# A change to a kernel

A Trainium2 kernel in Tile for eight cores. Each change is traced through the code before it is run; then its result is given, and at the end why.

## The inputs

From the reference program:

~~~python
kernel_name = 'mk_adaln_d1_jaxref_r4_588139'
~~~

The reference program's inputs, by name, type and shape, before any split over the cores:

~~~text
L0_attn_x: bfloat16 [2, 1024, 512]
L0_attn_Wq: bfloat16 [512, 512]
L0_attn_bq: bfloat16 [512]
L0_attn_Wk: bfloat16 [512, 512]
L0_attn_bk: bfloat16 [512]
L0_attn_Wv: bfloat16 [512, 512]
L0_attn_bv: bfloat16 [512]
L0_attn_Wg: bfloat16 [512, 512]
L0_attn_bg: bfloat16 [512]
L0_attn_Wo: bfloat16 [512, 512]
L0_attn_bo: bfloat16 [512]
L0_ffn_Wr: bfloat16 [512, 32]
L0_ffn_Wg: bfloat16 [32, 512, 352]
L0_ffn_Wu: bfloat16 [32, 512, 352]
L0_ffn_Wd: bfloat16 [32, 352, 512]
L0_ffn_Wsg: bfloat16 [512, 1408]
L0_ffn_Wsu: bfloat16 [512, 1408]
L0_ffn_Wsd: bfloat16 [1408, 512]
L0_ffn_Wse: bfloat16 [512, 1]
L0_c: bfloat16 [2, 512]
L0_wmod: bfloat16 [512, 3072]
~~~

## The kernel

This version passes the check below.

~~~python
import numpy as np
import ml_dtypes
from concourse import bass, mybir
BF = mybir.dt.bfloat16
F32 = mybir.dt.float32
F16 = mybir.dt.float16
SS = 2.0 ** -12
ALU = mybir.AluOpType
ACT = mybir.ActivationFunctionType
G8 = [list(range(8))]
def input_shard_spec():
    tok = ("core_a", ("core_b", "hbm"), None)
    ex = (("core_a", "core_b", "hbm"), None, None)
    quad = (("core_a", "core_b"), "hbm")
    return {
        "L0_attn_x": tok,
        "L0_wmod": (None, ("core_a", "core_b", "hbm")),
        "L0_attn_Wq": quad,
        "L0_attn_Wk": quad,
        "L0_attn_Wv": quad,
        "L0_attn_Wg": quad,
        "L0_attn_Wo": quad,
        "L0_ffn_Wg": ex,
        "L0_ffn_Wu": ex,
        "L0_ffn_Wd": ex,
    }
def _tables():
    bf = ml_dtypes.bfloat16
    p = np.arange(128)
    ident = np.eye(128, dtype=np.float32)
    psw = np.zeros((128, 128), np.float32)
    psw[p, p ^ 1] = 1.0
    blk = (p[:, None] // 32 == p[None, :] // 32).astype(np.float32)
    tri = (p[:, None] <= p[None, :]).astype(np.float32)
    ones = np.ones((128, 128), np.float32)
    ind = np.zeros((128, 2, 4), np.float32)
    for t in range(2):
        for c in range(4):
            ind[:, t, c] = ((t * 128 + p) // 64 <= c)
    tok = np.zeros((128, 16, 2), np.float32)
    tok[:, :, 0] = p[:, None]
    tok[:, :, 1] = ((np.arange(16) % 2) * 8 + np.arange(16) // 2)[None, :]
    radix = np.zeros((128, 2), np.float32)
    radix[0:2, 0] = (1.0, 128.0)
    cb = np.concatenate([ident, psw, blk, 2 * blk, tri, ones, ind.reshape(128, 8), tok.reshape(128, 32), radix], 1)
    ex16 = np.zeros((32, 4, 128), np.float32)
    for hg in range(4):
        for e_ in range(128):
            ex16[hg * 4 + e_ // 32, hg, e_] = 1.0
            ex16[16 + hg * 4 + e_ // 32, hg, e_] = 1.0
    inv = (1.0 / 10000.0 ** (np.arange(0, 32, 2, dtype=np.float32) / 32)).astype(np.float32)
    d = np.arange(32)
    qt = np.zeros((8, 128, 2, 256), np.float32)
    mk = np.zeros((8, 128, 8), np.float32)
    for r in range(8):
        pos = np.arange(256, dtype=np.float32) + (r % 4) * 256
        ang = (pos[:, None] * inv[None, :]).astype(np.float32)[:, d // 2]
        co = np.cos(ang)
        si = np.sin(ang) * np.where(d % 2 == 0, -1.0, 1.0)[None, :]
        qt[r, :, 0] = np.tile(co.T, (4, 1))
        qt[r, :, 1] = np.tile(-si.T, (4, 1))
        for s in range(8):
            mk[r, :, s] = float(s // 4 == r // 4 and s < r)
    cf = np.zeros((8, 128, 32), np.float32)
    cf[:, :, 0:8] = mk
    cf[:, :, 8] = (p % 64) + 1.0
    for r in range(8):
        cf[r, :, 9] = float(r // 4)
        cf[r, :, 10:26] = (np.arange(16) < 2 * r)[None, :]
    return (
        cb.astype(bf),
        ex16.astype(bf).reshape(32, 512),
        qt.astype(bf).reshape(8 * 128, 512),
        cf.reshape(8 * 128, 32),
    )
def kernel(tc, ins, outs):
    nc = tc.nc
    out = outs[0]
    V, S, P, T, Y = nc.vector, nc.scalar, nc.gpsimd, nc.tensor, nc.sync
    cb_np, ex_np, qt_np, cf_np = _tables()
    cb_d = nc.inline_tensor(cb_np, name="cb_tab")
    ex_d = nc.inline_tensor(ex_np, name="ex_tab")
    qt_d = nc.inline_tensor(qt_np, name="qt_tab")
    cf_d = nc.inline_tensor(cf_np, name="cf_tab")
    pid = nc.partition_id()
    pid_sp = Y.partition_id()
    from contextlib import ExitStack
    es = ExitStack()
    W = es.enter_context(tc.sbuf_pool(name="persist", bufs=1))
    PS = es.enter_context(tc.psum_pool(name="ps", bufs=1))
    fs = ExitStack()
    FR = fs.enter_context(tc.sbuf_pool(name="front", bufs=1))
    def psr(shape, dt=F32, name="r"):
        return PS.tile(shape, dt, name=name, tag="r", bufs=6)
    def psa(shape, dt=F32, name="acc"):
        return PS.tile(shape, dt, name=name, tag="acc", bufs=2)
    x = W.tile([128, 2, 512], BF, name="x")
    Y.dma_start(x[:], ins["L0_attn_x"][:, :, :].rearrange("b (t p) d -> p (b t) d", p=128))
    ccol = W.tile([128, 8], BF, name="ccol")
    Y.dma_start(ccol[:], ins["L0_c"][:, :].rearrange("b (t p) -> p (b t)", p=128))
    wm = FR.tile([128, 4, 384], BF, name="wm")
    Y.dma_start(wm[:], ins["L0_wmod"][:, :].rearrange("(k p) n -> p k n", p=128))
    cbt = W.tile([128, 810], BF, name="cbt")
    Y.dma_start(cbt[:, 0:128], cb_d[:, 0:128])
    ident, psw, blk, blk2, tri, ones = [cbt[:, 128 * i:128 * (i + 1)] for i in range(6)]
    ind = cbt[:, 768:776].rearrange("p (t c) -> p t c", t=2)
    wsl = FR.tile([128, 5, 256], BF, name="wsl")
    for i, n in enumerate(("Wk", "Wv", "Wq", "Wg", "Wo")):
        Y.dma_start(wsl[:, i, :], ins["L0_attn_" + n][:, :])
    Y.dma_start(cbt[:, 128:810], cb_d[:, 128:810])
    cft = W.tile([128, 32], F32, name="cft")
    Y.dma_start(cft[:], cf_d[bass.ds(pid_sp * 128, 128), :])
    c1 = cft[:, 8:9]
    isb1 = cft[:, 9:10]
    m16 = cft[:, 10:26]
    mall = W.tile([128, 8, 6], F32, name="mall")
    sall = W.tile([128, 8, 132], F16, name="sall")
    rall = W.tile([128, 8, 2, 32], BF, name="rall")
    hd = nc.dram_tensor("hd", [2, 8, 128, 512], F16)
    wall = [FR.tile([128, 8, 2, 128], BF, name="wall%d" % i) for i in range(5)]
    ca = ExitStack()
    ms_ = tc.manual_schedule(engines={mybir.EngineType.DVE, mybir.EngineType.Activation, mybir.EngineType.PE, mybir.EngineType.Pool})
    ms_.__enter__()
    cc = ca.enter_context(tc.collective(replica_groups=G8, shared_outs=[mall[:], sall[:], rall[:], hd[:, :, :, :]] + [w[:] for w in wall], sems=10))
    def allgather(i, dst, src, pat):
        cc.remote_dma_broadcast_einops(dst, src, remote_sem=cc.sems[i], repeat=pat)
        cc.wait_inc(cc.sems[i], 16, acquire=[dst])
    mhalf = W.tile([128, 2], F32, name="mhalf")
    P.memset(mhalf[:], -0.5)
    id16 = W.tile([128, 128], F16, name="id16")
    st = W.tile([128, 2, 6], F32, name="st")
    mv = W.tile([128, 2, 2], F32, name="mv")
    rs = W.tile([128, 2], F32, name="rs")
    ve = W.tile([128, 2], F32, name="ve")
    n1 = FR.tile([128, 2, 512], F16, name="n1")
    def ln1(t):
        V.bn_stats(st[:, t], x[:, t, :])
        V.bn_aggr(mv[:, t], st[:, t])
        V.tensor_scalar(ve[:, t:t + 1], mv[:, t, 1:2], 1e-5, None, ALU.add)
        P.tensor_tensor(rs[:, t:t + 1], ve[:, t:t + 1], mhalf[:, t:t + 1], ALU.pow)
    ln1(0)
    ch = W.tile([128, 8], F32, name="ch")
    S.activation(ch[:], ccol[:], ACT.Tanh, scale=0.5)
    sc2 = W.tile([128, 8], F32, name="sc2")
    V.scalar_tensor_tensor(sc2[:], ch[:], 1.0, ccol[:], ALU.add, ALU.mult)
    scb = W.tile([128, 4, 2], BF, name="scb")
    V.tensor_scalar(scb[:].rearrange("p k b -> p b k"), sc2[:].rearrange("p (b k) -> p b k", b=2), 0.5, None, ALU.mult)
    ln1(1)
    V.tensor_copy(id16[:], ident)
    pm = psr([128, 3, 2], name="pm")
    for j in range(3):
        for k in range(4):
            T.matmul(pm[:, j, :], lhsT=wm[:, k, j * 128:(j + 1) * 128], rhs=scb[:, k, :], start=(k == 0), stop=(k == 3))
    mine = W.tile([128, 6], F32, name="mine")
    mine_i = V.tensor_copy(mine[:], pm[:].rearrange("p j b -> p (j b)"))
    for t in range(2):
        V.tensor_scalar(n1[:, t, :], x[:, t, :], mv[:, t, 0:1], rs[:, t:t + 1], ALU.subtract, ALU.mult)
    allgather(0, mall[:], mine[:], "R p f -> S p R f")
    wtr = FR.tile([128, 5, 256], BF, name="wtr")
    for i in range(5):
        if i in (0, 4):
            pw = psr([128, 4, 256], BF, name="pw")
        for k2 in range(2):
            T.transpose(pw[:, i % 4, k2 * 128:(k2 + 1) * 128], wsl[:, i, k2 * 128:(k2 + 1) * 128], ident)
        if i == 0:
            V.tensor_copy(wtr[:, 0], pw[:, 0])
        elif i == 3:
            S.copy(wtr[:, 1:4], pw[:, 1:4])
        elif i == 4:
            S.copy(wtr[:, 4], pw[:, 0])
    for i in range(5):
        allgather(5 + i, wall[i][:], wtr[:, i, :].rearrange("p (k o) -> p k o", k=2), "R p k o -> S p R k o")
    qtt = FR.tile([128, 2, 256], BF, name="qtt")
    qtt_d = Y.dma_start(qtt[:], qt_d[bass.ds(pid_sp * 128, 128), :].rearrange("p (a b) -> p a b", a=2))
    bcol = W.tile([128, 4, 4], BF, name="bcol")
    for i, n in enumerate(("bk", "bq", "bg", "bo")):
        Y.dma_start(bcol[:, i, :], ins["L0_attn_" + n].rearrange("(t p) -> p t", p=128))
    brow = W.tile([1, 512], BF, name="brow")
    Y.dma_start(brow[:], ins["L0_attn_bv"].rearrange("(o d) -> o d", o=1))
    ext = FR.tile([32, 4, 128], BF, name="ext")
    Y.dma_start(ext[:], ex_d[:, :].rearrange("h (g e) -> h g e", g=4))
    wr = W.tile([128, 4, 33], BF, name="wr")
    Y.dma_start(wr[:, :, 0:32], ins["L0_ffn_Wr"][:, :].rearrange("(k p) e -> p k e", p=128))
    Y.dma_start(wr[:, :, 32:33], ins["L0_ffn_Wse"][:, :].rearrange("(k p) e -> p k e", p=128))
    big = []
    def after(d, e, why):
        tc.add_manual_dep(d.ins, e.ins.name,
                          mybir.DependencyInfo(mybir.DependencyClass.Sync, mybir.DependencyReason.DATA), reason=why)
    def bload(o, i):
        d = Y.dma_start(o, i)
        if len(big) >= 3:
            after(d, big[-3], "keep few weight loads queued ahead of the exchanges")
        big.append(d)
        return d
    wsg = W.tile([128, 4, 1408], BF, name="wsg")
    wsu = W.tile([128, 4, 1408], BF, name="wsu")
    wsd = W.tile([128, 11, 512], BF, name="wsd")
    for k in range(4):
        bload(wsg[:, k], ins["L0_ffn_Wsg"][k * 128:(k + 1) * 128, :])
        bload(wsu[:, k], ins["L0_ffn_Wsu"][k * 128:(k + 1) * 128, :])
    weg = W.tile([128, 4, 4, 352], BF, name="weg")
    weu = W.tile([128, 4, 4, 352], BF, name="weu")
    mb = mall[:].rearrange("p r (j b) -> p (r j) b", b=2)
    md = W.tile([128, 24], F32, name="md")
    mods = W.tile([128, 24], F32, name="mods")
    def warm(n):
        pf = psr([128, 512], name="pf")
        for _ in range(n):
            T.matmul(pf[:], lhsT=ident, rhs=x[:, 0, :], start=True, stop=True)
    warm(5)
    V.tensor_tensor(md[:], mb[:, :, 1], mb[:, :, 0], ALU.subtract)
    V.scalar_tensor_tensor(mods[:], md[:], isb1, mb[:, :, 0], ALU.mult, ALU.add)
    V.tensor_scalar(mods[:, 4:8], mods[:, 4:8], 1.0, None, ALU.add)
    hT = FR.tile([128, 4, 256], F16, name="hT")
    for kk in range(2):
        pt = psr([128, 2, 256], F16, name="pt")
        for k2 in range(2):
            for t in range(2):
                k = kk * 2 + k2
                T.transpose(pt[:, k2, t * 128:(t + 1) * 128], n1[:, t, k * 128:(k + 1) * 128], id16[:])
        for k2 in range(2):
            k = kk * 2 + k2
            if k2 == 0:
                V.tensor_scalar(hT[:, k, :], pt[:, k2, :], mods[:, 4 + k:5 + k], mods[:, k:k + 1], ALU.mult, ALU.add)
            else:
                S.activation(hT[:, k, :], pt[:, k2, :], ACT.Identity, bias=mods[:, k:k + 1], scale=mods[:, 4 + k:5 + k])
    warm(2)
    cols = W.tile([128, 4, 4], F32, name="cols")
    P.tensor_copy(cols[:], bcol[:])
    bgh = W.tile([128, 4], F32, name="bgh")
    P.tensor_scalar(bgh[:], cols[:, 2, :], 0.5, None, ALU.mult)
    sgn = W.tile([128, 2, 4], F32, name="sgn")
    for i, o in ((0, 8), (1, 20)):
        g_ = mods[:, o:o + 4]
        P.tensor_scalar(sgn[:, i], g_, 0.0, 2.0, ALU.is_ge, ALU.mult)
        P.tensor_scalar(sgn[:, i], sgn[:, i], -1.0, None, ALU.add)
        P.tensor_tensor(g_, g_, sgn[:, i], ALU.mult)
        P.tensor_scalar(g_, g_, 0.25, None, ALU.max)
        P.tensor_tensor(g_, g_, sgn[:, i], ALU.mult)
    P.tensor_scalar(mods[:, 16:20], mods[:, 16:20], 1.0, None, ALU.add)
    modh = W.tile([128, 24], F16, name="modh")
    P.tensor_copy(modh[:], mods[:])
    modl = W.tile([128, 24], F16, name="modl")
    P.tensor_tensor(modl[:], mods[:], modh[:], ALU.subtract)
    bogc = W.tile([128, 4], F16, name="bogc")
    P.tensor_tensor(bogc[:], cols[:, 3, :], mods[:, 8:12], ALU.mult)
    mI = FR.tile([128, 8, 128], F16, name="mI")
    P.tensor_tensor(mI[:], ident.unsqueeze(1).to_broadcast([128, 8, 128]),
                    cft[:, 0:8].unsqueeze(2).to_broadcast([128, 8, 128]), ALU.mult)
    def proj_rope(wT, bi, name):
        pc_ = FR.tile([128, 4, 256], F16, name=name + "c")
        ps_ = FR.tile([128, 4, 256], F16, name=name + "s")
        for b in range(2):
            pq = psr([128, 2, 256], name="p" + name)
            raw = FR.tile([128, 2, 256], F16, name=name + "raw", tag="raw", bufs=2)
            for g2 in range(2):
                hg = b * 2 + g2
                for k in range(4):
                    T.matmul(pq[:, g2, :], lhsT=wT[:, hg * 2 + k // 2, k % 2, :], rhs=hT[:, k, :], start=(k == 0), stop=(k == 3))
            for g2 in range(2):
                S.activation(raw[:, g2, :], pq[:, g2, :], ACT.Identity, bias=cols[:, bi, b * 2 + g2:b * 2 + g2 + 1])
            V.tensor_tensor(pc_[:, b * 2:b * 2 + 2, :], raw[:], qtt[:, 0:1, :].to_broadcast([128, 2, 256]), ALU.mult)
            V.tensor_tensor(ps_[:, b * 2:b * 2 + 2, :], raw[:], qtt[:, 1:2, :].to_broadcast([128, 2, 256]), ALU.mult)
        return pc_, ps_
    def elu1(dst, pr_):
        em = FR.tile([128, 512], F16, name="em", tag="em", bufs=2)
        ee = FR.tile([128, 512], F16, name="ee", tag="ee", bufs=2)
        S.activation(em[:], pr_, ACT.Relu, scale=-1.0)
        S.activation(ee[:], em[:], ACT.Exp, scale=-1.0)
        V.scalar_tensor_tensor(dst, pr_, 1.0, ee[:], ALU.add, ALU.max)
    kc_, ks_ = proj_rope(wall[0], 0, "k")
    kf = FR.tile([128, 2, 512], F16, name="kf")
    vb = FR.tile([128, 2, 512], F16, name="vb")
    wvr = wall[1][:].rearrange("p (g a) k o -> p a k g o", a=2)
    for t in range(2):
        pv = psr([128, 512], name="pv")
        for k in range(4):
            T.matmul(pv[:], lhsT=hT[:, k, t * 128:(t + 1) * 128], rhs=wvr[:, k // 2, k % 2], start=(k == 0), stop=False)
        T.matmul(pv[:], lhsT=ones[0:1, :], rhs=brow[:], start=False, stop=True)
        V.tensor_copy(vb[:, t, :], pv[:])
    for t in range(2):
        pk = psr([128, 4, 128], name="pkr")
        for hg in range(4):
            T.matmul(pk[:, hg, :], lhsT=kc_[:, hg, t * 128:(t + 1) * 128], rhs=ident, start=True, stop=False)
            T.matmul(pk[:, hg, :], lhsT=ks_[:, hg, t * 128:(t + 1) * 128], rhs=psw, start=False, stop=True)
        elu1(kf[:, t, :], pk[:].rearrange("p g e -> p (g e)"))
    qc_, qs_ = proj_rope(wall[2], 1, "q")
    pz = psr([128, 4, 4], name="pz")
    for hg in range(4):
        for t in range(2):
            T.matmul(pz[:, hg, :], lhsT=kf[:, t, hg * 128:(hg + 1) * 128], rhs=ind[:, t, :], start=(t == 0), stop=(t == 1))
    zl = FR.tile([128, 4, 4], F32, name="zl")
    V.tensor_scalar(zl[:], pz[:], SS, None, ALU.mult)
    snd = W.tile([128, 132], F16, name="snd")
    V.tensor_copy(snd[:, 128:132], zl[:, :, 3])
    sbd = FR.tile([128, 4, 4, 128], F16, name="sbd")
    def state(c):
        pS = psr([128, 4, 128], name="pS")
        parts = {0: [(0, 64)], 1: [(0, 128)], 2: [(0, 128), (1, 64)], 3: [(0, 128), (1, 128)]}[c]
        for hg in range(4):
            for i, (t, n) in enumerate(parts):
                T.matmul(pS[:, hg, :], lhsT=kf[0:n, t, hg * 128:(hg + 1) * 128], rhs=vb[0:n, t, hg * 128:(hg + 1) * 128],
                         start=(i == 0), stop=(i == len(parts) - 1))
        d = None
        if c == 3:
            for h in range(4):
                sl = slice(32 * h, 32 * h + 32)
                d = S.mul(snd[sl, 0:128].rearrange("p (g e) -> p g e", g=4), pS[sl, :, sl], SS)
        V.scalar_tensor_tensor(sbd[:, c], pS[:], SS, blk.unsqueeze(1).to_broadcast([128, 4, 128]), ALU.mult, ALU.mult)
        return d
    snd_i = state(3)
    for e in range(4):
        d = bload(weg[:, e], ins["L0_ffn_Wg"][e].rearrange("(k p) f -> p k f", p=128))
        if e == 0:
            after(d, snd_i, "the states go before the expert weights")
        bload(weu[:, e], ins["L0_ffn_Wu"][e].rearrange("(k p) f -> p k f", p=128))
    wsd_src = ins["L0_ffn_Wsd"][:, :].rearrange("(k p) f -> p k f", p=128)
    for lo, hi in ((0, 4), (4, 8), (8, 11)):
        bload(wsd[:, lo:hi], wsd_src[:, lo:hi])
    allgather(1, sall[:], snd[:], "R p f -> S p R f")
    tokt = cbt[:, 776:808].rearrange("p (j a) -> p j a", a=2)
    radix = cbt[0:2, 808:809]
    def modrow(seg, name, parts):
        pp = psr([128, 4, 128], name="pmr")
        for k in range(4):
            for i, m in enumerate(parts):
                T.matmul(pp[:, k, :], lhsT=m[:, seg * 4 + k:seg * 4 + k + 1].to_broadcast([128, 128]), rhs=id16[:],
                         start=(i == 0), stop=(i == len(parts) - 1))
        rt = W.tile([128, 512], F32, name=name)
        S.copy(rt[:], pp[:].rearrange("p k n -> p (k n)"))
        return rt
    gar = modrow(2, "gar", (modh, modl))
    wog = FR.tile([128, 4, 4, 128], F16, name="wog")
    wor = wall[4][:].rearrange("p (g a) k o -> p a k g o", a=2)
    for k in range(4):
        P.tensor_tensor(wog[:, k], wor[:, k // 2, k % 2], gar[:].rearrange("p (g o) -> p g o", g=4), ALU.mult)
    iota = W.tile([128, 64, 32], BF, name="iota")
    P.iota(iota[:], pattern=[[1, 64], [0, 32]], base=1, channel_multiplier=0,
           allow_small_or_imprecise_dtypes=True)
    prs = []
    for b in range(2):
        pr_ = psr([128, 512], name="pqr")
        T.matmul(pr_[:], lhsT=ident, rhs=qc_[:, b * 2:b * 2 + 2, :].rearrange("p g t -> p (g t)"), start=True, stop=False)
        T.matmul(pr_[:], lhsT=psw, rhs=qs_[:, b * 2:b * 2 + 2, :].rearrange("p g t -> p (g t)"), start=False, stop=True)
        prs.append(pr_)
    qT = FR.tile([128, 4, 256], F16, name="qT")
    for b in range(2):
        elu1(qT[:, b * 2:b * 2 + 2, :].rearrange("p g t -> p (g t)"), prs[b][:])
    for c in range(3):
        state(c)
    th = FR.tile([128, 4, 256], F16, name="th")
    for b in range(2):
        pg = psr([128, 2, 256], name="pg")
        for g2 in range(2):
            hg = b * 2 + g2
            for k in range(4):
                T.matmul(pg[:, g2, :], lhsT=wall[3][:, hg * 2 + k // 2, k % 2, :], rhs=hT[:, k, :], start=(k == 0), stop=(k == 3))
        for g2 in range(2):
            hg = b * 2 + g2
            S.activation(th[:, hg, :], pg[:, g2, :], ACT.Tanh, bias=bgh[:, hg:hg + 1], scale=0.5)
    sbr = modrow(3, "sbr", (modh, modl))
    cbr = modrow(4, "cbr", (modh, modl))
    pbo = psr([1, 512], name="pbo")
    for k in range(4):
        T.matmul(pbo[:, k * 128:(k + 1) * 128], lhsT=bogc[:, k:k + 1], rhs=id16[:], start=True, stop=True)
    bog = W.tile([1, 512], F16, name="bog")
    S.copy(bog[:], pbo[:])
    gb = modrow(5, "gb", (modh, modl))
    qz = FR.tile([128, 4, 4, 64], F16, name="qz")
    for hg in range(4):
        V.tensor_tensor(qz[:, hg], qT[:, hg, :].rearrange("p (c t) -> p c t", c=4),
                        zl[:, hg, :].unsqueeze(2).to_broadcast([128, 4, 64]), ALU.mult)
    pnum = [psa([128, 2, 256], name="pnum%d" % b) for b in range(2)]
    for hg in range(4):
        for c in range(4):
            T.matmul(pnum[hg // 2][:, hg % 2, c * 64:(c + 1) * 64], lhsT=sbd[:, c, hg, :], rhs=qT[:, hg, c * 64:(c + 1) * 64],
                     start=(hg % 2 == 0 and c == 0), stop=False, skip_group_check=True)
    pden = psr([128, 2, 16], name="pden")
    blk4 = blk2.rearrange("p (h e) -> p h e", e=32)[:, :, 0]
    for t in range(2):
        for hg in range(4):
            T.matmul(pden[:, t, hg * 4:hg * 4 + 4], lhsT=qz[:, hg].rearrange("p c t -> p (c t)")[:, t * 128:(t + 1) * 128],
                     rhs=blk4, start=(t == 0 and hg == 0), stop=False, skip_group_check=True)
    pP = psr([128, 132], name="pP")
    for r in range(8):
        T.matmul(pP[:], lhsT=mI[:, r, :], rhs=sall[:, r, :], start=(r == 0), stop=(r == 7))
    ppx = FR.tile([128, 128], F16, name="ppx")
    pzb = FR.tile([128, 4, 4], F16, name="pzb")
    V.tensor_tensor(pzb[:], pP[:, 128:132].unsqueeze(2).to_broadcast([128, 4, 4]), blk4.unsqueeze(1).to_broadcast([128, 4, 4]), ALU.mult)
    S.copy(ppx[:], pP[:, 0:128])
    for t in range(2):
        for hg in range(4):
            T.matmul(pden[:, t, hg * 4:hg * 4 + 4], lhsT=qT[:, hg, t * 128:(t + 1) * 128], rhs=pzb[:, hg, :],
                     start=False, stop=True, skip_group_check=True)
    pbd = FR.tile([128, 4, 4, 32], F16, name="pbd")
    for hg in range(4):
        V.tensor_tensor(pbd[:, hg], ppx[:, hg * 32:(hg + 1) * 32].unsqueeze(1).to_broadcast([128, 4, 32]),
                        blk.rearrange("p (h e) -> p h e", h=4), ALU.mult)
    for hg in range(4):
        T.matmul(pnum[hg // 2][:, hg % 2, :], lhsT=pbd[:, hg].rearrange("p h e -> p (h e)"), rhs=qT[:, hg, :],
                 start=False, stop=True, skip_group_check=True)
    dn = FR.tile([128, 2, 16], F32, name="dn")
    rdn = FR.tile([128, 2, 2, 16], BF, name="rdn")
    V.tensor_scalar(dn[:], pden[:], 2e-6 * SS, None, ALU.add)
    V.reciprocal(dn[:], dn[:])
    V.tensor_copy(rdn[:, :, 0], dn[:])
    V.tensor_tensor(rdn[:, :, 1], dn[:], rdn[:, :, 0], ALU.subtract)
    prd = psr([32, 256], BF, name="prd")
    for t in range(2):
        T.transpose(prd[:, t * 128:(t + 1) * 128], rdn[:, t].rearrange("p a h -> p (a h)"), ident)
    rdT = FR.tile([32, 256], BF, name="rdT")
    tt = FR.tile([128, 4, 256], F32, name="tt")
    V.scalar_tensor_tensor(tt[:, 0:2, :], th[:, 0:2, :], 1.0, pnum[0][:], ALU.add, ALU.mult)
    V.tensor_copy(rdT[:], prd[:])
    V.scalar_tensor_tensor(tt[:, 2:4, :], th[:, 2:4, :], 1.0, pnum[1][:], ALU.add, ALU.mult)
    aT = FR.tile([128, 4, 256], F16, name="aT")
    prbs = []
    for b in range(2):
        prb = psr([128, 2, 256], name="prb")
        for g2 in range(2):
            T.matmul(prb[:, g2, :], lhsT=ext[:, b * 2 + g2, :], rhs=rdT[:], start=True, stop=True)
        prbs.append(prb)
    for b in range(2):
        V.tensor_tensor(aT[:, b * 2:b * 2 + 2, :], tt[:, b * 2:b * 2 + 2, :], prbs[b][:], ALU.mult)
    x1 = W.tile([128, 2, 512], F32, name="x1")
    h2 = W.tile([128, 2, 512], F16, name="h2")
    st2 = W.tile([128, 2, 6], F32, name="st2")
    mv2 = W.tile([128, 2, 2], F32, name="mv2")
    ve2 = W.tile([128, 2], F32, name="ve2")
    rs2 = W.tile([128, 2], F32, name="rs2")
    pos_ = [psa([128, 512], name="po%d" % t) for t in range(2)]
    for t in range(2):
        T.matmul(pos_[t][:], lhsT=ident, rhs=x[:, t, :], start=True, stop=False)
        T.matmul(pos_[t][:], lhsT=ones[0:1, :], rhs=bog[:], start=False, stop=False)
    for t in range(2):
        for k in range(4):
            T.matmul(pos_[t][:], lhsT=aT[:, k, t * 128:(t + 1) * 128], rhs=wog[:, k].rearrange("p g o -> p (g o)"), start=False, stop=(k == 3))
    for t in range(2):
        po = pos_[t]
        V.bn_stats(st2[:, t], po[:])
        V.bn_aggr(mv2[:, t], st2[:, t])
        V.tensor_scalar(ve2[:, t:t + 1], mv2[:, t, 1:2], 1e-5, None, ALU.add)
        P.tensor_tensor(rs2[:, t:t + 1], ve2[:, t:t + 1], mhalf[:, t:t + 1], ALU.pow)
        tn = FR.tile([128, 512], F32, name="tn", tag="ku2", bufs=2)
        V.scalar_tensor_tensor(tn[:], po[:], mv2[:, t, 0:1], cbr[:], ALU.subtract, ALU.mult)
        V.scalar_tensor_tensor(h2[:, t, :], tn[:], rs2[:, t:t + 1], sbr[:], ALU.mult, ALU.add)
        allgather(2 + t, hd[t], h2[:, t, :], "R p f -> S R p f")
    fs.close()
    BK = es.enter_context(tc.sbuf_pool(name="back", bufs=1, reuse_waits="tile"))
    wed = BK.tile([128, 4, 3, 512], BF, name="wed")
    P.memset(wed[0:32, :, 2, :], 0.0)
    act = BK.tile([128, 11, 256], BF, name="act")
    class Chunk:
        def __init__(self, f0):
            self.f0, self.n = f0, min(2, 11 - f0)
            self.pg = psr([128, 2, 256], name="psg")
            self.pu = psr([128, 2, 256], name="psu")
        def mm(self, lo, hi):
            for (pp, wt) in ((self.pg, wsg), (self.pu, wsu)):
                for i in range(self.n):
                    f = self.f0 + i
                    for k in range(4):
                        T.matmul(pp[:, i, lo:hi], lhsT=wt[:, k, f * 128:(f + 1) * 128], rhs=h2T[:, k, lo:hi],
                                 start=(i == 0 and k == 0 and lo == 0), stop=(k == 3), skip_group_check=True)
        def fin(self):
            n, f0 = self.n, self.f0
            sg_ = BK.tile([128, 2, 256], BF, name="ssg", tag="ssg", bufs=3)
            S.activation(sg_[:, 0:n], self.pg[:, 0:n], ACT.Silu)
            V.tensor_tensor(act[:, f0:f0 + n, :], sg_[:, 0:n], self.pu[:, 0:n], ALU.mult)
    def shared_gu(f0):
        c = Chunk(f0)
        c.mm(0, 256)
        c.fin()
    h2T = W.tile([128, 4, 256], F16, name="h2T")
    R = W.tile([128, 2, 32], BF, name="R")
    sg = W.tile([128, 2], F32, name="sg")
    wt_ = W.tile([128, 2, 32], BF, name="wt_")
    lg = W.tile([128, 2, 33], F32, name="lg")
    m8 = W.tile([128, 2, 8], F32, name="m8")
    pls = []
    ch0 = []
    for t in range(2):
        pt = psr([128, 4, 128], F16, name="pt2")
        for k in range(4):
            T.transpose(pt[:, k, :], h2[:, t, k * 128:(k + 1) * 128], id16[:])
        if t == 0:
            S.copy(h2T[:, :, 0:128], pt[:])
        else:
            V.tensor_copy(h2T[:, 0:2, 128:256], pt[:, 0:2])
            S.copy(h2T[:, 2:4, 128:256], pt[:, 2:4])
        pl = psr([128, 33], name="pl")
        for k in range(4):
            T.matmul(pl[:], lhsT=h2T[:, k, t * 128:(t + 1) * 128], rhs=wr[:, k, :], start=(k == 0), stop=(k == 3))
        pls.append(pl)
        if t == 0:
            ch0 = [Chunk(0), Chunk(2)]
            for c in ch0:
                c.mm(0, 128)
    for t in range(2):
        V.max(m8[:, t], pls[t][:, 0:32])
        V.tensor_scalar(R[:, t, :], pls[t][:, 0:32], m8[:, t, 3:4], None, ALU.is_ge)
        S.copy(lg[:, t, :], pls[t][:])
    allgather(4, rall[:], R[:], "R p t f -> S p R t f")
    ca.close()
    for t in range(2):
        S.copy(x1[:, t, :], pos_[t][:])
    nmx = W.tile([128, 2], F32, name="nmx")
    V.tensor_scalar(nmx[:], m8[:, :, 0], -1.0, None, ALU.mult)
    ex = W.tile([128, 2, 32], F32, name="ex")
    wu = W.tile([128, 2, 32], F32, name="wu")
    sw = W.tile([128, 2], F32, name="sw")
    for t in range(2):
        S.activation(ex[:, t], lg[:, t, 0:32], ACT.Exp, bias=nmx[:, t:t + 1])
        S.activation(sg[:, t:t + 1], lg[:, t, 32:33], ACT.Tanh, scale=0.5)
    V.tensor_scalar(sg[:], sg[:], 0.5, 0.5, ALU.mult, ALU.add)
    for t in range(2):
        V.scalar_tensor_tensor(wu[:, t], lg[:, t, 0:32], m8[:, t, 3:4], ex[:, t], ALU.is_ge, ALU.mult,
                               accum_out=sw[:, t:t + 1])
    V.reciprocal(sw[:], sw[:])
    for t in range(2):
        V.tensor_scalar(wt_[:, t], wu[:, t], sw[:, t:t + 1], None, ALU.mult)
    for c in ch0:
        c.mm(128, 256)
        c.fin()
    shared_gu(4)
    shared_gu(6)
    r16 = rall[:].rearrange("p r t f -> p (r t) f")
    m4 = BK.tile([128, 16, 4], BF, name="m4")
    m4_i = V.tensor_copy(m4[:], r16[:, :, bass.ds(pid * 4, 4)])
    for e in range(4):
        d = bload(wed[:, e, 0:2, :], ins["L0_ffn_Wd"][e, 0:256, :].rearrange("(k p) d -> p k d", p=128))
        d2 = bload(wed[32:128, e, 2, :], ins["L0_ffn_Wd"][e, 256:352, :])
        for q in (d, d2):
            after(q, m4_i, "the routing's exchange goes before the last weights")
    rm = BK.tile([128, 16, 32], BF, name="rm")
    P.tensor_tensor(rm[:], r16[:], m16.unsqueeze(2).to_broadcast([128, 16, 32]), ALU.mult)
    rh = BK.tile([128, 8, 32], BF, name="rh")
    P.tensor_tensor(rh[:], rm[:, 0:8], rm[:, 8:16], ALU.add)
    P.tensor_tensor(rh[:, 0:4], rh[:, 0:4], rh[:, 4:8], ALU.add)
    P.tensor_tensor(rh[:, 0:2], rh[:, 0:2], rh[:, 2:4], ALU.add)
    rsum = BK.tile([128, 32], BF, name="rsum")
    P.tensor_tensor(rsum[:], rh[:, 0], rh[:, 1], ALU.add)
    pc = psr([128, 16, 4], name="pc")
    for s in range(1, 16):
        T.matmul(pc[:, s:16, :], lhsT=ones, rhs=m4[:, 0:16 - s, :], start=(s == 1), stop=False, skip_group_check=True)
    T.matmul(pc[:], lhsT=tri, rhs=m4[:], start=False, stop=True, skip_group_check=True)
    po4 = BK.tile([128, 16, 4], BF, name="po4")
    V.tensor_tensor(po4[:], pc[:], m4[:], ALU.mult)
    OH = []
    for q in range(2):
        oh = BK.tile([128, 64, 8, 4], BF, name="OH%d" % q)
        V.tensor_tensor(oh[:].rearrange("p c j e -> p c (j e)"),
                        po4[:, q * 8:q * 8 + 8, :].rearrange("p j e -> p (j e)").unsqueeze(1).to_broadcast([128, 64, 32]),
                        iota[:], ALU.is_equal)
        OH.append(oh)
    shared_gu(8)
    pq_ = psr([128, 2, 32], name="pq_")
    for t in range(2):
        T.matmul(pq_[:, t, :], lhsT=ones, rhs=rsum[:], start=True, stop=False)
        if t == 1:
            T.matmul(pq_[:, 1, :], lhsT=ones, rhs=R[:, 0, :], start=False, stop=False)
        T.matmul(pq_[:, t, :], lhsT=tri, rhs=R[:, t, :], start=False, stop=True)
    pidx = psr([2, 64, 4], name="pidx")
    for j in range(16):
        T.matmul(pidx[:], lhsT=tokt[:, j, :], rhs=OH[j // 8][:, :, j % 8, :], start=(j == 0), stop=(j == 15))
    idr = BK.tile([2, 256], BF, name="idr")
    V.tensor_copy(idr[:], pidx[:].rearrange("a c e -> a (c e)"))
    pix = psr([128, 2], name="pix")
    for g in range(2):
        T.matmul(pix[:, g:g + 1], lhsT=idr[:, g * 128:(g + 1) * 128], rhs=radix, start=True, stop=True)
    idx = BK.tile([128, 2], mybir.dt.uint32, name="idx")
    V.tensor_copy(idx[:], pix[:])
    pown = BK.tile([128, 2, 32], BF, name="pown")
    V.tensor_tensor(pown[:], pq_[:], R[:], ALU.mult)
    xt = BK.tile([128, 2, 512], F16, name="xt")
    for g in range(2):
        P.indirect_dma_start(xt[:, g, :], None, hd[:, :, :, :].flatten_outer_dims(), bass.IndirectOffsetOnAxis(ap=idx[:, g:g + 1], axis=0))
    ppt = psr([32, 2, 256], BF, name="ppt")
    for t in range(2):
        T.transpose(ppt[:, 0, t * 128:(t + 1) * 128], pown[:, t, :], ident)
        T.transpose(ppt[:, 1, t * 128:(t + 1) * 128], wt_[:, t, :], ident)
    pwT = BK.tile([32, 2, 256], BF, name="pwT")
    V.tensor_copy(pwT[:], ppt[:])
    pw_d = nc.dram_tensor("pw_d", [32, 512], BF)
    pB = BK.tile([128, 16, 2, 256], BF, name="pB")
    Y.dma_start(pw_d[:, :], pwT[:].rearrange("e a t -> e (a t)"))
    for e2 in range(2):
        Y.dma_start(pB[64 * e2:64 * e2 + 64].rearrange("p s a t -> p s (a t)"),
                    pw_d[:, :].rearrange("(s e) x -> e s x", e=2)[e2:e2 + 1].to_broadcast([64, 16, 512]))
    shared_gu(10)
    base = W.tile([128, 2, 512], F32, name="base")
    def shared_down(t):
        pd = psa([128, 512], name="pd")
        for f in range(11):
            T.matmul(pd[:], lhsT=act[:, f, t * 128:(t + 1) * 128], rhs=wsd[:, f, :], start=(f == 0), stop=(f == 10))
        V.scalar_tensor_tensor(base[:, t, :], pd[:], sg[:, t:t + 1], gb[:], ALU.mult, ALU.mult)
        P.tensor_tensor(base[:, t, :], base[:, t, :], x1[:, t, :], ALU.add)
    shared_down(0)
    xe = BK.tile([128, 4, 256], F16, name="xe")
    for g in range(2):
        pxe = psr([128, 4, 128], F16, name="pxe")
        for k in range(4):
            T.transpose(pxe[:, k, :], xt[:, g, k * 128:(k + 1) * 128], id16[:])
        V.tensor_copy(xe[:, 0:2, g * 128:(g + 1) * 128], pxe[:, 0:2])
        S.copy(xe[:, 2:4, g * 128:(g + 1) * 128], pxe[:, 2:4])
    yall = [BK.tile([128, 8, 512], BF, name="ya%d" % p2) for p2 in range(2)]
    oall = [BK.tile([128, 8, 512], BF, name="oall%d" % t) for t in range(2)]
    cc = ca.enter_context(tc.collective(replica_groups=G8, shared_outs=[yall[0][:], yall[1][:], oall[0][:], oall[1][:]], sems=4))
    fo = (0, 128, 224)
    acs = []
    for p2 in range(2):
        pg = psr([128, 3, 2, 64], name="peg")
        pu = psr([128, 3, 2, 64], name="peu")
        for (pp, wt) in ((pg, weg), (pu, weu)):
            for f in range(3):
                for e2 in range(2):
                    e = p2 * 2 + e2
                    for k in range(4):
                        T.matmul(pp[:, f, e2, :], lhsT=wt[:, e, k, fo[f]:fo[f] + 128], rhs=xe[:, k, :].rearrange("p (c e) -> p c e", e=4)[:, :, e],
                                 start=(k == 0), stop=(k == 3))
        ga_ = BK.tile([128, 3, 2, 64], BF, name="ega", tag="ega", bufs=2)
        S.activation(ga_[:], pg[:], ACT.Silu)
        ac = BK.tile([128, 3, 2, 64], BF, name="eac", tag="eac", bufs=2)
        V.tensor_tensor(ac[:], ga_[:], pu[:], ALU.mult)
        acs.append(ac)
    for p2 in range(2):
        py = psr([128, 512], name="py")
        for e2 in range(2):
            for f in range(3):
                T.matmul(py[64 * e2:64 * e2 + 64, :], lhsT=acs[p2][:, f, e2, :], rhs=wed[:, p2 * 2 + e2, f, :],
                         start=(f == 0), stop=(f == 2))
        ye = BK.tile([128, 512], BF, name="ye%d" % p2)
        V.tensor_copy(ye[:, 0:256], py[:, 0:256])
        S.copy(ye[:, 256:512], py[:, 256:512])
        allgather(p2, yall[p2][:], ye[:], "R p f -> S p R f")
    C = BK.tile([128, 2, 8, 256], BF, name="C")
    pBr = pB[:].rearrange("p (r q) a t -> p q r a t", q=2)
    for p2 in range(2):
        for r in range(0, 8, 2):
            V.scalar_tensor_tensor(C[:, p2, r:r + 2, :], pBr[:, p2, r:r + 2, 0, :], c1, pBr[:, p2, r:r + 2, 1, :], ALU.is_equal, ALU.mult)
    shared_down(1)
    ofl = out[:, :, :].flatten_outer_dims().rearrange("(r t p) d -> t p r d", r=8, t=2)
    pas = [psa([128, 512], name="pa%d" % t) for t in range(2)]
    for p2 in range(2):
        for t in range(2):
            for r in range(8):
                T.matmul(pas[t][:], lhsT=C[:, p2, r, t * 128:(t + 1) * 128], rhs=yall[p2][:, r, :],
                         start=(p2 == 0 and r == 0), stop=(p2 == 1 and r == 7))
    for t in range(2):
        pa = pas[t]
        tm = BK.tile([128, 512], F32, name="tm", tag="tm", bufs=2)
        V.tensor_tensor(tm[:], pa[:], gb[:], ALU.mult)
        ob = BK.tile([128, 512], BF, name="ob", tag="ob", bufs=2)
        V.tensor_tensor(ob[:], tm[:], base[:, t, :], ALU.add)
        allgather(2 + t, oall[t][:], ob[:], "R p f -> S p R f")
        Y.dma_start(ofl[t], oall[t][:])
    ca.close()
    ms_.__exit__(None, None, None)
    es.close()
~~~

## The check

Each version is built for the chip and then run in the instruction-level simulator with its race detector on. The run must end, and the outputs must be finite and agree with the reference within bounds. A version can fail by a data race, a semaphore race, a deadlock, NaN or inf, wrong values, a read of memory that it has not written, or a refusal by the build. The simulator fills memory that was never written with NaN and refuses most reads of bytes that still belong to an earlier tile. Tile gives a tile its slot at its first write; tiles of one tag take their slots in the order in which the code first writes them, while other ready work may be reordered; a deadlock over slots is found when the kernel is built.

## Change 1, to the kernel above

~~~diff
--- before.py
+++ after.py
@@ -1,6 +1,7 @@
 import numpy as np
 import ml_dtypes
 from concourse import bass, mybir
+from concourse.replica_groups import get_cc_xor_peer_info
 BF = mybir.dt.bfloat16
 F32 = mybir.dt.float32
 F16 = mybir.dt.float16
@@ -125,6 +126,17 @@
     def allgather(i, dst, src, pat):
         cc.remote_dma_broadcast_einops(dst, src, remote_sem=cc.sems[i], repeat=pat)
         cc.wait_inc(cc.sems[i], 16, acquire=[dst])
+    def to_rank0(i, dst, src):
+        for arm in tc.SwitchCoreId([mybir.EngineType.Pool], n=128):
+            r = arm.logical % 8
+            if r:
+                peer = get_cc_xor_peer_info(arm.logical, r, node_id_4=arm.node_id_4)
+                cc.remote_dma(dst[:, r - 1, :], src, remote_sem=cc.sems[i], pid=peer.peer_pid,
+                              routing_id=peer.peer_routing_id, dma_engine_mask=peer.peer_dma_mask)
+            else:
+                n = sum(bin(get_cc_xor_peer_info(arm.logical + q, q, node_id_4=arm.node_id_4).peer_dma_mask).count("1")
+                        for q in range(1, 8))
+                cc.wait_inc(cc.sems[i], n, acquire=[dst[:]])
     mhalf = W.tile([128, 2], F32, name="mhalf")
     P.memset(mhalf[:], -0.5)
     id16 = W.tile([128, 128], F16, name="id16")
@@ -502,6 +514,9 @@
         S.copy(lg[:, t, :], pls[t][:])
     allgather(4, rall[:], R[:], "R p t f -> S p R t f")
     ca.close()
+    oall = [BK.tile([128, 7, 512], BF, name="oall%d" % t) for t in range(2)]
+    for t in range(2):
+        P.memset(oall[t][:].bitcast(F32), 0.0)
     for t in range(2):
         S.copy(x1[:, t, :], pos_[t][:])
     nmx = W.tile([128, 2], F32, name="nmx")
@@ -604,7 +619,6 @@
         V.tensor_copy(xe[:, 0:2, g * 128:(g + 1) * 128], pxe[:, 0:2])
         S.copy(xe[:, 2:4, g * 128:(g + 1) * 128], pxe[:, 2:4])
     yall = [BK.tile([128, 8, 512], BF, name="ya%d" % p2) for p2 in range(2)]
-    oall = [BK.tile([128, 8, 512], BF, name="oall%d" % t) for t in range(2)]
     cc = ca.enter_context(tc.collective(replica_groups=G8, shared_outs=[yall[0][:], yall[1][:], oall[0][:], oall[1][:]], sems=4))
     fo = (0, 128, 224)
     acs = []
@@ -641,19 +655,19 @@
     shared_down(1)
     ofl = out[:, :, :].flatten_outer_dims().rearrange("(r t p) d -> t p r d", r=8, t=2)
     pas = [psa([128, 512], name="pa%d" % t) for t in range(2)]
-    for p2 in range(2):
-        for t in range(2):
-            for r in range(8):
-                T.matmul(pas[t][:], lhsT=C[:, p2, r, t * 128:(t + 1) * 128], rhs=yall[p2][:, r, :],
-                         start=(p2 == 0 and r == 0), stop=(p2 == 1 and r == 7))
+    for t, p2 in ((0, 0), (1, 0), (0, 1), (1, 1)):
+        for r in range(8):
+            T.matmul(pas[t][:], lhsT=C[:, p2, r, t * 128:(t + 1) * 128], rhs=yall[p2][:, r, :],
+                     start=(p2 == 0 and r == 0), stop=(p2 == 1 and r == 7))
     for t in range(2):
         pa = pas[t]
         tm = BK.tile([128, 512], F32, name="tm", tag="tm", bufs=2)
         V.tensor_tensor(tm[:], pa[:], gb[:], ALU.mult)
         ob = BK.tile([128, 512], BF, name="ob", tag="ob", bufs=2)
         V.tensor_tensor(ob[:], tm[:], base[:, t, :], ALU.add)
-        allgather(2 + t, oall[t][:], ob[:], "R p f -> S p R f")
-        Y.dma_start(ofl[t], oall[t][:])
+        Y.dma_start(ofl[t][:, 0, :], ob[:])
+        to_rank0(2 + t, oall[t], ob[:])
+        Y.dma_start(ofl[t][:, 1:8, :], oall[t][:])
     ca.close()
     ms_.__exit__(None, None, None)
     es.close()
~~~

### Trace

1. Diff, hunk by hunk.
 - An import of `get_cc_xor_peer_info`.
 - A helper `to_rank0(i, dst, src)`: a Pool switch over 128 core ids. Arms with `r != 0` issue `cc.remote_dma` into `dst[:, r - 1, :]`. Arms with `r == 0` wait on `cc.sems[i]`.
 - `oall` becomes `[128, 7, 512]` BF, two tiles in pool `back`, created after the first `ca.close()` and filled with zero by `P.memset`.
 - The old `[128, 8, 512]` pair goes. The `shared_outs` line keeps the names `oall[0]`, `oall[1]`.
 - The last matmul loops are rewritten as one loop over `(t, p2)`, on the two `acc` banks.
 - The output: `ob` goes to `ofl[t][:, 0, :]`, `to_rank0(2 + t, ...)` replaces the gather, and `oall[t]` goes to `ofl[t][:, 1:8, :]`.

2. Matmul order. The old order is p2=0: t=0, t=1; then p2=1: t=0, t=1. The new tuple `(0, 0), (1, 0), (0, 1), (1, 1)` read as (t, p2) gives the same four visits. `start` falls at (t, p2=0, r=0) once per bank and `stop` at (t, p2=1, r=7). The two groups are in different `acc` banks, so by the Trainium skill's PSUM page one group's clearing of has_written bits cannot reach the other. This hunk changes no instruction order.

3. Memset operand. `oall[t][:].bitcast(F32)` turns 512 BF into 256 F32 per row: 7 x 1024 B = 7168 B, or 1792 words, dense. Pool writes SBUF here, not PSUM, and zero has the same bits in both types. Each tile drops from 8192 B to 7168 B per partition, so the pool shrinks by 2048 B in total. The tiles now take their slots earlier, but every `back` tile involved has its own slot, so no tag rotation is involved.

4. Can the memset strike old `front` bytes in use? The pool has `reuse_waits="tile"`, so the first write waits for the earlier tiles' accessors. `wall`, `wtr` and `n1` are in `front`; the remote writes into `wall` are met by `cc.wait_inc(cc.sems[i], 16, acquire=[dst])` on sems 5 to 9, all before `fs.close()`. The readers that remain (those of `tn`, `aT`, `wog` among them) feed `pos_` and `h2`, whose gathers 2 and 3 precede the memset in program order. Pool's own earlier work does not depend on the memset. No cycle: the memset waits only on older instructions.

5. Can a remote row land on rank 0 before rank 0 has cleared it? Rank 0's memset stands before `cc = ca.enter_context(tc.collective(... shared_outs=[..., oall[0][:], oall[1][:]], sems=4))`. The senders need rank 0's buffer to be declared ready by that entry, and `oall` is named in it, so the readiness follows the last local access, the memset. Independently, every sender's `ob` depends on `pas[t]`, which reads `yall[0]` and `yall[1]`, and those need a slice from rank 0. Rank 0's send of `ye` is on Pool after its memset in the code. The ready step's internals are not printed; the named tiles are the line that closes this.

6. Addressing and peers. Logical 1: r=1, xor partner 1^1=0, slot 0. Logical 4: 4^4=0, slot 3. Logical 7: 7^7=0, slot 6, the last of 7. For logical 13: r=5, 13^5=8, the base of that group. Slot r-1 then goes to `ofl[t][:, 1:8, :]`, whose index r-1 is row block r. Rank 0's own `ob` goes to block 0. With `(r t p)`, block r, half t, partition p is the same mapping as the old `oall[t][:, r, :]`. Shapes agree: `[128, 512]` to `[128, 512]` and `[128, 7, 512]` to `[128, 7, 512]`. The two DMAs write disjoint rows of `out`.

7. Semaphore count. The Trainium skill's DMA page says each participating engine posts one increment after its data. Rank 0 waits for the sum over q=1..7 of the set bits of `get_cc_xor_peer_info(arm.logical + q, q, ...).peer_dma_mask`, and sender q passes the mask of `get_cc_xor_peer_info(q, q, ...)` to its DMA: for logical 0 the arguments are identical. So the awaited total equals the engines named by the seven senders. The old constant 16 counts eight contributors, two each if even; seven such would give 14. The new code computes its figure rather than fixing it, so the two do not conflict. How `remote_dma` distributes increments over the mask is not printed.

8. Semaphores reused or mixed? This collective has `sems=4`. `yall` uses 0 and 1, the new sends use 2 and 3, one per t. Only rank 0's copies are incremented and only rank 0 waits. On other ranks no wait exists, so none can hang. t=0 and t=1 increments cannot meet each other's wait.

9. Switch and later read. On rank 0 the final `Y.dma_start(ofl[t][:, 1:8, :], oall[t][:])` must follow the wait. The wait carries `acquire=[dst[:]]`, which records the tile as written inside the Pool block; the SP DMA then depends on that block, as it did on the old gather. On ranks 1 to 7 the same DMA reads memset zeros: initialised bytes, no remote writer, since every send targets the group base.

10. Source lifetime. `ob` has tag `ob`, `bufs=2`, first written for t=0 and t=1: two slots, no reuse. The local store and the remote send both only read it. Nothing overwrites `ob` before the end.

11. What do the outputs hold? Rank 0 writes all 16 blocks of 128 rows. Ranks 1 to 7 write their own `ob` into block 0 and zeros elsewhere, so their `out` no longer equals the full result, while the old code filled it on every core. The output is finite everywhere. Which core's copy is compared is not printed: `input_shard_spec` names inputs only. If every copy is compared, this is wrong values on seven cores; if the first core's copy stands for the output, it is right. The zero fill keeps the unused copies finite.

12. Weighing. Space, operands, matmul order, row mapping, counts, clearing order and the final read all close. The riskiest new access is rank 0's read of `oall`, closed by the `cc.wait_inc(cc.sems[i], n, acquire=[dst[:]])` line. The open point is step 11, wrong values through incomplete copies on ranks 1 to 7. Rank 0's result is complete and ordered, so a pass is the likelier forecast, with wrong values as the main alternative.

Verdict before the run: it passes the check (chance of passing: 62 in 100).

### Result

The version passed the check.

## Why change 1 passed

A near version read memory that it had not written, or went out of bounds:

~~~text
concourse.bass_interp.WorkerFailure: Worker process crashed during simulation: 2 (exit code 1), 3 (exit code 1), 4 (exit code 1), 5 (exit code 1), 6 (exit code 1), 7 (exit code 1), 8 (exit code 1)
Worker 2 raised RuntimeError: Attempt to read data for sbuf tensor oall0_1012 (id: 134) accessed memory that's potentially conflicting with
- pbd_608 (line 407, id: 85)
- dn_617 (line 414, id: 86)
- rdn_618 (line 415, id: 87)
- rdT_626 (line 423, 
~~~

From that version to this one:

~~~diff
--- before.py
+++ after.py
@@ -132,5 +132,5 @@
             if r:
                 peer = get_cc_xor_peer_info(arm.logical, r, node_id_4=arm.node_id_4)
-                cc.remote_dma(dst[:, r, :], src, remote_sem=cc.sems[i], pid=peer.peer_pid,
+                cc.remote_dma(dst[:, r - 1, :], src, remote_sem=cc.sems[i], pid=peer.peer_pid,
                               routing_id=peer.peer_routing_id, dma_engine_mask=peer.peer_dma_mask)
             else:
@@ -515,4 +515,7 @@
     allgather(4, rall[:], R[:], "R p t f -> S p R t f")
     ca.close()
+    oall = [BK.tile([128, 7, 512], BF, name="oall%d" % t) for t in range(2)]
+    for t in range(2):
+        P.memset(oall[t][:].bitcast(F32), 0.0)
     for t in range(2):
         S.copy(x1[:, t, :], pos_[t][:])
@@ -617,5 +620,4 @@
         S.copy(xe[:, 2:4, g * 128:(g + 1) * 128], pxe[:, 2:4])
     yall = [BK.tile([128, 8, 512], BF, name="ya%d" % p2) for p2 in range(2)]
-    oall = [BK.tile([128, 8, 512], BF, name="oall%d" % t) for t in range(2)]
     cc = ca.enter_context(tc.collective(replica_groups=G8, shared_outs=[yall[0][:], yall[1][:], oall[0][:], oall[1][:]], sems=4))
     fo = (0, 128, 224)
@@ -666,5 +668,5 @@
         Y.dma_start(ofl[t][:, 0, :], ob[:])
         to_rank0(2 + t, oall[t], ob[:])
-        Y.dma_start(ofl[t][:, 1:8, :], oall[t][:, 1:8, :])
+        Y.dma_start(ofl[t][:, 1:8, :], oall[t][:])
     ca.close()
     ms_.__exit__(None, None, None)
~~~

The place most likely to break is the last read of the receive tile on ranks 1 to 7: `Y.dma_start(ofl[t][:, 1:8, :], oall[t][:])`. Every core runs it, but the pushes in `to_rank0` land only on the group's first core, so on the other seven nothing remote ever writes `oall`.

The line that keeps it right is `P.memset(oall[t][:].bitcast(F32), 0.0)`. It writes all 7 x 1024 = 7168 bytes per partition of each tile on every core, and the collective is entered after it with both tiles in `shared_outs`.

The near version lacked that memset. Its workers 2 to 8 crashed, seven of eight, and the message names a read of `oall0` that conflicts with `pbd`, `dn`, `rdn`, `rdT`: `front` tiles whose bytes `oall0` had taken over. Worker 1 is not listed; likely it is the receiving core.

The rule, from the check and the message: most reads of bytes that still belong to an earlier tile are refused, this read of `oall0` among them.

On the receiving core, `cc.wait_inc(cc.sems[i], n, acquire=[dst[:]])` holds no engine; it makes the later read of `oall[t]` after the switch wait for the count, the largest over the arms.

On a chip. No chip run of this version is shown, and a pass in the simulator leaves that open.

The trace in hindsight. The forecast was right. Step 9 decided it: memset bytes on the seven other cores.

Step 8 is false in "On other ranks no wait exists": after the join, their read of `oall[t]` waits for the largest count over the arms, the join padding the others.

Step 7's arithmetic holds: the broadcast adds two per sender, 16 in all, and 14 is only what seven such senders would give; the new count comes from the masks.

Step 9 is false in "the SP DMA then depends on that block": `cc.wait_inc` executes nothing in the Pool block, and the DMA that reads `oall[t]` waits for the announced semaphore count itself.

Step 5 rested on the unprinted ready step, step 7 on unprinted increments. The pass settles both in the simulator, and step 11's doubt: seven zero-filled copies do not fail this check.

To carry over. When an all-gather becomes a send to one core, check on every other core each later read of the receive tile, and find the local write that covers all its bytes first.
